# A change to a kernel

A Trainium2 kernel in raw Bass. Each change is traced through the code before it is run; then its result is given, and at the end why.

## The inputs

From the reference program:

~~~python
kernel_name = 'mk_macaron_d1_jaxref_r8_69a2a2'
_drawn_inputs = setup_inputs
def setup_inputs(seed: int=0):
    np.random.seed(seed)
    _w = jnp.asarray
    def _L0_attn_setup():
        import jax, jax.numpy as jnp
        import numpy as np
        COSINE_SIM_SCALE = 8.0
        LN_EPS = 1e-05
        HEADS = 8
        def _l2norm(t, eps=1e-12):
            return t * jax.lax.rsqrt(jnp.sum(t * t, axis=-1, keepdims=True) + eps)
        key = jax.random.key(seed)
        k1, k2, k3 = jax.random.split(key, 3)
        b, n, dim = (2, 256, 128)
        inner = 64
        return {'x': jax.random.normal(k1, (b, n, dim), dtype=jnp.float32), 'ln_w': jnp.ones((dim,), dtype=jnp.float32), 'ln_b': jnp.zeros((dim,), dtype=jnp.float32), 'w_qkv': jax.random.normal(k2, (dim, 3 * inner), dtype=jnp.float32) * 0.02, 'w_out': jax.random.normal(k3, (inner, dim), dtype=jnp.float32) * 0.02}
    _L0_attn_in = _L0_attn_setup()
    def _L0_ffn_setup():
        import jax, jax.numpy as jnp
        import numpy as np
        TEMPERATURE = 0.5
        CAPACITY_FACTOR = 1.25
        TOP_K = 1
        key = jax.random.key(seed)
        ks = jax.random.split(key, 5)
        B, S, D, H, E = (4, 256, 128, 256, 8)
        s = 0.02
        return {'x': jax.random.normal(ks[0], (B, S, D), jnp.float32), 'gate_w': jax.random.normal(ks[1], (E, D), jnp.float32) * s, 'gate_b': jnp.zeros((E,), jnp.float32), 'rms_w': jnp.ones((E,), jnp.float32), 'w1': jax.random.normal(ks[2], (E, D, H), jnp.float32) * s, 'b1': jnp.zeros((E, H), jnp.float32), 'w2': jax.random.normal(ks[3], (E, H, D), jnp.float32) * s, 'b2': jnp.zeros((E, D), jnp.float32)}
    _L0_ffn_in = _L0_ffn_setup()
    _d = {'L0_attn_x': _L0_attn_in['x'], 'L0_attn_ln_w': _L0_attn_in['ln_w'], 'L0_attn_ln_b': _L0_attn_in['ln_b'], 'L0_attn_w_qkv': _L0_attn_in['w_qkv'], 'L0_attn_w_out': _L0_attn_in['w_out'], 'L0_ffn_gate_w': _L0_ffn_in['gate_w'], 'L0_ffn_gate_b': _L0_ffn_in['gate_b'], 'L0_ffn_rms_w': _L0_ffn_in['rms_w'], 'L0_ffn_w1': _L0_ffn_in['w1'], 'L0_ffn_b1': _L0_ffn_in['b1'], 'L0_ffn_w2': _L0_ffn_in['w2'], 'L0_ffn_b2': _L0_ffn_in['b2']}
    _x0 = _d['L0_attn_x']
    _d['L0_attn_x'] = jax.random.normal(jax.random.fold_in(jax.random.key(seed), 1), (2, 1024, 128), dtype=_x0.dtype)
    del _x0
    return _d
def setup_inputs(seed=0):
    import zlib
    import numpy as np
    out = dict(_drawn_inputs(seed))
    spreads = {'L0_attn_ln_w': (1.0, 0.6),
     'L0_attn_ln_b': (0.0, 0.8),
     'L0_ffn_gate_b': (0.0, 0.8),
     'L0_ffn_rms_w': (1.0, 0.6),
     'L0_ffn_b1': (0.0, 0.1),
     'L0_ffn_b2': (0.0, 0.1)}
    factors = {'L0_attn_w_qkv': 4.813, 'L0_attn_w_out': 4.617, 'L0_ffn_gate_w': 8.0}
    for name, (base, spread) in spreads.items():
        noise = np.random.default_rng([zlib.crc32(name.encode()), seed]).standard_normal(out[name].shape)
        drawn = base * np.exp(spread * noise) if base else spread * noise
        out[name] = jnp.asarray(drawn.astype(out[name].dtype))
    for name, factor in factors.items():
        out[name] = (out[name] * factor).astype(out[name].dtype)
    return out
~~~

## The kernel

This version passes the check below. Parts that the changes do not touch are left out, as marked.

~~~python
from contextlib import ExitStack
import concourse.bass as bass
import numpy as np
from concourse import mybir
from concourse.alu_op_type import AluOpType as ALU
P = 128
BATCH, SEQ, DIM = 2, 1024, 128
TOKENS = BATCH * SEQ
TILES = TOKENS // P
GROUP_TILES = 4
GROUP = GROUP_TILES * P
GROUPS = TOKENS // GROUP
EXPERTS, HIDDEN = 8, 256
CHUNKS = EXPERTS * HIDDEN // P
WEIGHT_PARTS = 4
PART = CHUNKS * P // WEIGHT_PARTS
WARM_UP = 12
LAG = 3
RING = 4
# ... lines 20 to 35 left out
LAST = GROUPS - 1
# ... lines 37 to 52 left out
COL_B1, COL_LNW, COL_LNB, COL_GATE = 0, CHUNKS, CHUNKS + 1, CHUNKS + 2
SMALL = CHUNKS + 2 + EXPERTS
# ... lines 55 to 60 left out
def build(nc, x, ln_w, ln_b, w_qkv, w_out, gate_w, gate_b, rms_w, w1, b1, w2, b2, out):
# ... lines 62 to 68 left out
    with ctx:
# ... lines 70 to 73 left out
        x_sb = sb("x_sb", [P, TILES, DIM])
# ... lines 75 to 77 left out
        w_raw = sb("w_raw", [P, 2 * CHUNKS * P])
        w1_raw, w2_raw = w_raw[:, 0:CHUNKS * P], w_raw[:, CHUNKS * P:2 * CHUNKS * P]
        w1_hi = sb("w1_hi", [P, CHUNKS * P], f32r)
        w1_lo = sb("w1_lo", [P, CHUNKS * P], f32r)
        w2_hi = sb("w2_hi", [P, CHUNKS * P], f32r)
        w2_lo = sb("w2_lo", [P, CHUNKS * P], f32r)
        h = sb("h", [P, RING, GROUP])
        h_hi = sb("h_hi", [P, RING, GROUP], f32r)
        h_lo = sb("h_lo", [P, RING, GROUP], f32r)
# ... lines 87 to 147 left out
        gate_mm, gate_logits_done, gate_self, gate_rms_done, gate_shifted, gate_tanh_done, gate_ready = (
            sem(n) for n in ("gate_mm", "gate_logits_done", "gate_self", "gate_rms_done", "gate_shifted", "gate_tanh_done",
                             "gate_ready"))
        up_done, gelu_done, h_hi_done, split_done, down_done = (
            sem(n) for n in ("up_done", "gelu_done", "h_hi_done", "split_done", "down_done"))
        cols_zero = sem("cols_zero")
        y_evac, y_t, resid = sem("y_evac"), sem("y_t"), sem("resid")
        qkv_mm, qkv_copied, sq_done, seed_done, newton_done, qkn_done, hi16_done, stack_done, stack_t, qT_done, kT_done = (
            sem(n) for n in ("qkv_mm", "qkv_copied", "sq_done", "seed_done", "newton_done", "qkn_done", "hi16_done",
                             "stack_done", "stack_t", "qT_done", "kT_done"))
        scores_done, exp_done, mask_done, pv_done = (sem(n) for n in ("scores_done", "exp_done", "mask_done", "pv_done"))
        v_zero = sem("v_zero")
        o_copied, rden_done, o_scaled_done, o_ready = sem("o_copied"), sem("rden_done"), sem("o_scaled_done"), sem("o_ready")
        o_zero = sem("o_zero")
        job_filled, job_emptied = sem("job_filled"), sem("job_emptied")
        units = [(b, qg, quad) for b in range(BATCH) for qg in range(Q_GROUPS) for quad in range(QUADS)]
        steps = []
        for u, (b, qg, quad) in enumerate(units):
            items = score_items(qg)
            for k, item in enumerate(items):
                for pair in range(2):
                    steps.append(dict(unit=u, b=b, qg=qg, quad=quad, pair=pair, item=item, first=(k == 0),
                                      last=(k == len(items) - 1), local=k,
                                      diagonal=any(kt >= GROUP_TILES * qg for kt, *_ in item)))
        masks_until, n_masks = [], 0
        for st in steps:
            n_masks += len(st["item"]) if st["diagonal"] else 0
            masks_until.append(n_masks)
        quad_steps = len(steps) // 2
        quads_until_unit = [max(i for i, st in enumerate(steps) if st["unit"] == u) // 2 + 1 for u in range(len(units))]
        last_quad = [n - 1 for n in quads_until_unit]
        halves = ((0, 1), (2, 3))
        SEED_OPS = 4
        pairs = len(units) // QUADS
        first_of_pair = [0] + [quads_until_unit[QUADS * i - 1] for i in range(1, pairs)]
        q1, q2, q3 = first_of_pair[1:]
        jobs = [(q1, "ln", LAST), (q1 + 1, "project", (0, 0)), (q1 + 2, "project", (0, 1)),
                (q1 + 5, "qkv", 0), (q1 + 6, "qkv", 1), (q1 + 7, "q_stack", LAST - 1), (q1 + 8, "k_stack", LAST - 1),
                (q1 + 12, "q_stack", LAST), (q2 + 1, "k_stack", LAST),
                (q2 + 4, "project", (1, 0)), (q2 + 5, "project", (1, 1)),
                (q3 + 1, "project", (2, 0)), (q3 + 2, "project", (2, 1)), (q3 + 5, "ffn_ln", 0),
                (quad_steps, "project", (pairs - 1, None))]
        assert len({at for at, *_ in jobs}) == len(jobs)
        job_number = {(kind, arg): n for n, (_, kind, arg) in enumerate(jobs)}
        def score_set(s):
            return s % 2 if s < 4 else (s - 2) % S_SETS
        def set_reader(s):
            return s - 2 if s in (2, 3) else None if s == 4 or s < 2 else s - S_SETS
        def output_bank(pair):
            return 7 - pair % 2
        def job_bank(n):
            at = jobs[n][0]
            return 13 - output_bank(steps[2 * min(at, quad_steps - 1)]["unit"] // QUADS)
        def pair_of_job(n):
            return steps[2 * min(jobs[n][0], quad_steps - 1)]["unit"] // QUADS
        def v_part(quad):
            return slice(SPREAD * quad, SPREAD * quad + HEAD_DIM)
        def v_of(tiles, quad):
            return v_ones[:, tiles, 4 * quad:4 * quad + 4, v_part(quad)]
# ... lines 207 to 212 stand in the diff
            return first * F + here if layer == 0 else second * F + (first - second) * GROUPS + here
        def ffn_groups(eng, layer, group):
            group(0)
            if layer == 0:
                for g in range(1, GROUPS - 1):
                    group(g)
            else:
                with eng.Fori(1, GROUPS - 1) as g:
                    group(g)
            group(GROUPS - 1)
        def schedule(layer, g):
            if not isinstance(g, int):
                return AT
            return AT_ZERO if (layer, g) == (0, 0) else AT_LAST if (layer, g) == (0, LAST) else AT_THIRD if (layer, g) == (0, 2) else AT_FIRST if (layer, g) == (1, 0) else AT
        def v_columns(qkv, quad):
            at = 2 * INNER + INNER // QUADS * quad
            return qkv[:, :, at:at + INNER // QUADS].rearrange("p t (h d) -> p t h d", h=4)
        def zero_fill(eng, tiles, done):
            eng.memset(v_ones[:, tiles, 0:4, HEAD_DIM + 1:ROW], 0.0).then_inc(done, 1)
            eng.memset(v_ones[:, tiles, 4:8, 0:SPREAD], 0.0).then_inc(done, 1)
            eng.memset(v_ones[:, tiles, 4:8, SPREAD + HEAD_DIM + 1:ROW], 0.0).then_inc(done, 1)
        def qkv_banks(p):
            return (BANK_LN, BANK_QT) if p == LAST - 1 else (BANK_QT, BANK_KT)
        def stack_words(stack):
            return stack[:, :, :].rearrange("p h r -> p (h r)").bitcast(f32)
        def newton_steps(p):
            return 3 if p >= LAST - 1 else 4
        def newton_until(p):
            return 3 * sum(newton_steps(i) for i in range(p + 1))
        def inverse_lengths(eng, p, rounds=range(3)):
            eng.wait_ge(seed_done, SEED_OPS * p + SEED_OPS)
            for step in rounds:
                done = newton_until(p - 1) + newton_steps(p) * step
                if done:
                    eng.wait_ge(newton_done, done)
                eng.tensor_tensor(newton[:, :, :], rnorm[:, :, :], rnorm[:, :, :], ALU.mult).then_inc(newton_done, 1)
                eng.wait_ge(newton_done, done + 1)
                eng.tensor_tensor(newton[:, :, :], newton[:, :, :], ss[:, :, :], ALU.mult).then_inc(newton_done, 1)
                eng.wait_ge(newton_done, done + 2)
                if newton_steps(p) == 3:
                    eng.scalar_tensor_tensor(rnorm[:, :, :], newton[:, :, :], 1.5, rnorm[:, :, :], ALU.subtract,
                                             ALU.mult).then_inc(newton_done, 1)
                else:
                    eng.tensor_scalar(newton[:, :, :], newton[:, :, :], 1.0, -1.5, ALU.mult, ALU.add).then_inc(newton_done, 1)
                    eng.wait_ge(newton_done, done + 3)
                    eng.tensor_tensor(rnorm[:, :, :], rnorm[:, :, :], newton[:, :, :], ALU.mult).then_inc(newton_done, 1)
        def low_features(eng, g):
            part = ds(g * GROUP, GROUP)
            eng.tensor_tensor(xT_lo[:, part], xf[:, FFN, :], xT_hi[:, part].bitcast(f32), ALU.subtract).then_inc(xT_ready, 1)
        def unit_vectors(eng, p):
            if p < LAST:
                eng.wait_ge(qkv_copied, p + 1)
            else:
                eng.wait_ge(job_emptied, job_number["qkv", 1] + 1)
            if p:
                eng.wait_ge(stack_done, 2 * p)
            eng.wait_ge(newton_done, newton_until(p))
            for which in range(2):
                eng.tensor_tensor(
                    qkn[:, which, :, :].rearrange("p (t h) d -> p t h d", t=GROUP_TILES),
                    qk_raw[:, :, INNER * which:INNER * which + INNER].rearrange("p t (h d) -> p t h d", h=HEADS),
                    rnorm[:, :, HEADS * which:HEADS * which + HEADS].unsqueeze(3)
                    .to_broadcast([P, GROUP_TILES, HEADS, HEAD_DIM]), ALU.mult).then_inc(qkn_done, 1)
        def high_parts():
# ... lines 277 to 280 left out
        def low_parts(eng, p):
            eng.wait_ge(hi16_done, 2 * p + 2)
            for stack, which, at in ((q_stack, 0, 2 * HEAD_DIM), (k_stack, 1, HEAD_DIM)):
                eng.tensor_tensor(stack[:, :, at:at + HEAD_DIM], qkn[:, which, :, :], stack[:, :, 0:HEAD_DIM],
# ... lines 285 to 287 left out
        def _(sp):
# ... lines 289 to 299 left out
            sp.dma_start(small[0:CHUNKS, :], b1.rearrange("e (c p) -> (e c) p", p=P)).then_inc(small_in, 16)
            sp.dma_start(small[CHUNKS:CHUNKS + 1, :], ln_w.unsqueeze(0)).then_inc(small_in, 16)
            sp.dma_start(small[CHUNKS + 1:CHUNKS + 2, :], ln_b.unsqueeze(0)).then_inc(small_in, 16)
            sp.dma_start(small[CHUNKS + 2:SMALL, :], gate_w).then_inc(small_in, 16)
# ... lines 304 to 320 left out
            for g in range(GROUPS):
                for tiles in (halves if g == LAST else (range(GROUP_TILES),)):
                    t0, t1 = 4 * g + tiles[0], 4 * g + tiles[-1] + 1
                    sp.wait_ge(resid, GROUP_TILES * GROUPS + t1)
# ... lines 325 to 327 left out
        def _(pe):
# ... lines 329 to 340 left out
            def gate_product(F):
                pe.wait_ge(xf_done[FFN], F + 1)
                pe.wait_ge(gate_logits_done, F)
                if isinstance(F, int) and F == 0:
# ... lines 345 to 350 left out
            def up(layer, F, c, g):
                n = CHUNKS * F + c
                if not (isinstance(n, int) and n < RING):
                    pe.wait_ge(gelu_done, n - RING + 1)
                bank = ps[:, BANK_H + c % RING, :]
                w = slice(P * c, P * c + P)
                cols_g = ds(g * GROUP, GROUP)
                starts = isinstance(n, int) and n < CHUNKS and c % 4 == 0
                if c == 0:
                    if layer == 1 and isinstance(g, int) and g == 0:
# ... lines 361 to 372 left out
            def down(layer, F, c):
                starts = isinstance(F, int) and F == 0 and c % 4 == 0
                w = slice(P * c, P * c + P)
                y = ps[:, BANK_Y, :]
                if vector_rounds(layer, c, F):
                    pe.wait_ge(h_hi_done, rounded_until(layer, F, c))
                else:
                    pe.wait_ge(gelu_done, CHUNKS * F + c + 1)
                if starts:
                    pe.wait_ge(w2_hi_ready, c // 4 + 1)
                pe.matmul(y, w2_hi[:, w], h_hi[:, c % RING, :], start=(c == 0), stop=False)
                if starts:
                    pe.wait_ge(w2_ready, c // 4 + 1)
                pe.matmul(y, w2_lo[:, w], h_hi[:, c % RING, :], start=False, stop=False)
                pe.wait_ge(split_done, CHUNKS * F + c + 1)
                pe.matmul(y, w2_hi[:, w], h_lo[:, c % RING, :], start=False, stop=(c == CHUNKS - 1)).then_inc(down_done, 1)
# ... lines 389 to 399 left out
            def ffn_group(layer, g):
                F = GROUPS * layer + g
                last = isinstance(g, int) and g == LAST
                first = isinstance(g, int) and g == 0
                operands = layer == 0
                at = schedule(layer, g)
                for c in range(CHUNKS):
                    if c:
                        down(layer, F, c)
                    if c + LAG < CHUNKS:
                        up(layer, F, c + LAG, g)
                    elif not last:
                        up(layer, F + 1, c + LAG - CHUNKS, g + 1)
# ... lines 413 to 428 left out
                    if c == at["ln_transpose"] and not last:
                        if layer or not first:
                            pe.wait_ge(resid, GROUP_TILES * F)
                        ln_transpose(FFN, F + 1, max(g - 1, 0) if layer == 0 else LAST)
                    if operands and g >= 1 and c == at["att_transpose"]:
                        pe.wait_ge(resid, GROUP_TILES * F)
# ... lines 435 to 437 left out
                    if operands and last and c == at["first_scores"]:
                        pe.wait_ge(qT_done, 1)
                        pe.wait_ge(kT_done, 1)
                        pe.wait_ge(gelu_done, CHUNKS * GROUPS - 2)
                        scores(0)
                    if operands and last and c >= at["att_qkv"]:
                        if c == at["att_qkv"]:
                            pe.wait_ge(gelu_done, CHUNKS * GROUPS)
# ... lines 446 to 490 left out
            def pv(k):
# ... lines 492 to 495 left out
                opens, closes = st["first"] and st["quad"] == 0, st["last"] and st["quad"] == QUADS - 1
                if opens and pair == 0:
                    pe.wait_ge(kT_done, LAST - 1)
                if opens and pair == 1:
                    pe.wait_ge(resid, GROUP_TILES * GROUPS)
# ... lines 501 to 513 left out
            def fill(n):
# ... lines 515 to 524 left out
                elif kind in ("ln", "ffn_ln"):
# ... lines 526 to 529 left out
                elif kind == "qkv":
# ... lines 531 to 533 left out
                elif kind == "project":
# ... lines 535 to 539 left out
            def keep_busy(times):
                for _ in range(times):
                    pe.matmul(ps[:, BANK_H + RING - 1, 0:P], ones[:, :], ones[:, :], start=True, stop=True)
# ... lines 543 to 554 left out
            for c in range(LAG):
# ... lines 556 to 560 left out
            for k in range(quad_steps + PV_LAG):
# ... lines 562 to 579 left out
                if k >= PV_LAG:
                    if k == quad_steps + PV_LAG - 1:
                        for c in range(LAG):
# ... lines 583 to 597 left out
        def _(act):
# ... lines 599 to 617 left out
            def copy_qkv(p):
# ... lines 619 to 624 left out
                for half, qkv in qkv_halves(p):
                    for quad in range(QUADS):
                        last = nc.scalar.activation(v_of(slice(4 * p + 2 * half, 4 * p + 2 * half + 2), quad),
                                                    v_columns(qkv, quad), ACT.Copy)
                last.then_inc(qkv_copied, 1)
# ... lines 630 to 643 left out
            def gelu(layer, F, c):
                n = CHUNKS * F + c
                act.wait_ge(up_done, n + 1)
                slot = c % RING
                bias = cols[:, COL_B1 + c:COL_B1 + c + 1]
                if not (isinstance(n, int) and n < RING):
                    act.wait_ge(split_done, n - RING + 1)
                    act.wait_ge(down_done, n - RING + 1)
                first = nc.scalar.activation(h[:, slot, :], ps[:, BANK_H + slot, :], ACT.Gelu, bias=bias)
                if not vector_rounds(layer, c, F):
                    nc.scalar.activation(h_hi[:, slot, :], ps[:, BANK_H + slot, :], ACT.Gelu, bias=bias).then_inc(gelu_done, 1)
                else:
                    first.then_inc(gelu_done, 1)
# ... lines 657 to 664 left out
            def evacuate_y(F):
                act.wait_ge(down_done, CHUNKS * F + CHUNKS)
                if not (isinstance(F, int) and F == 0):
                    act.wait_ge(y_t, F)
                at_end = isinstance(F, int) and F == 2 * GROUPS - 1
# ... lines 670 to 673 left out
            def ffn_group(layer, g):
                F = GROUPS * layer + g
                last = isinstance(g, int) and g == GROUPS - 1
                first = isinstance(g, int) and g == 0
                operands = layer == 0
                at = schedule(layer, g)
                for c in range(CHUNKS):
                    if layer == 0 and first and c in (2, 5):
                        weight_hi(2 + c // 5)
                    if operands and last and c == CHUNKS - LAG:
                        nc.scalar.activation(table_use[:, 1:2], ones[:, 0:1], ACT.Exp)
                        exp_scores(0)
                    if operands and last and c == CHUNKS - LAG + 1:
                        exp_scores(1)
                        exp_scores(2)
                    if c == CHUNKS - 1:
                        evacuate_y(F)
                    if c + LAG < CHUNKS:
                        gelu(layer, F, c + LAG)
                    elif not last:
                        gelu(layer, F + 1, c + LAG - CHUNKS)
                    if operands and g >= 2:
# ... lines 696 to 701 left out
                        if c == at["k_copy"] and not last:
# ... lines 703 to 705 left out
                    if c == at["ln_copy"] and not last:
# ... lines 707 to 733 left out
            for c in range(LAG):
# ... lines 735 to 737 left out
        def _(dve):
# ... lines 739 to 743 left out
            def wait_stats(kind, n):
                dve.wait_ge(bn_done[kind], GROUP_TILES * n + GROUP_TILES)
                dve.wait_ge(rstd_done[kind], n)
            def aggregate(kind, tiles=range(GROUP_TILES)):
                for i in tiles:
                    dve.bn_aggr(mean_var[:, kind, i, :], bn_part[:, kind, i, :]).then_inc(mv_done[kind], 1)
            def normalise(kind, n, g, tiles=range(GROUP_TILES), jobs_before=0):
                dve.wait_ge(rstd_done[kind], n + 1)
                dve.wait_ge(ln_t[kind], n - jobs_before)
                for i in tiles:
                    dve.tensor_scalar(xn[:, kind, i, :], x_tile(g, i), mean_var[:, kind, i, 0:1], rstd[:, kind, i:i + 1],
                                      ALU.subtract, ALU.mult).then_inc(xn_done[kind], 1)
            def per_tile(v):
                return v.unsqueeze(2).to_broadcast([P, GROUP_TILES, EXPERTS])
            def per_expert(v):
                return v.unsqueeze(1).to_broadcast([P, GROUP_TILES, EXPERTS])
            def gate_logits(F):
                dve.wait_ge(gate_mm, F + 1)
                dve.transpose(gate_rows[:, :, :].rearrange("p t r -> p (t r)"),
                              ps[:, BANK_GATE, 0:GROUP_TILES * ROW]).then_inc(gate_logits_done, 1)
                dve.wait_ge(gate_logits_done, F + 1)
                dve.tensor_tensor(logits[:, :, :], gate_rows[:, :, 0:EXPERTS], per_expert(gate_b_row[:, :]), ALU.add).then_inc(gate_self, 1)
                dve.wait_ge(gate_self, 7 * F + 1)
                dve.tensor_tensor(gate_tmp[:, :, :], logits[:, :, :], logits[:, :, :], ALU.mult).then_inc(gate_self, 1)
                dve.wait_ge(gate_self, 7 * F + 2)
                dve.tensor_reduce(gate_ms[:, :], gate_tmp[:, :, :], AX.X, ALU.add).then_inc(gate_self, 1)
                dve.wait_ge(gate_self, 7 * F + 3)
                dve.tensor_scalar(gate_ms[:, :], gate_ms[:, :], 1.0 / EXPERTS, RMS_EPS, ALU.mult, ALU.add).then_inc(gate_self, 1)
            def gate_shift(F):
                dve.wait_ge(gate_rms_done, F + 1)
                dve.tensor_tensor(gate_tmp[:, :, :], logits[:, :, :], per_tile(gate_rms[:, :]), ALU.mult).then_inc(gate_self, 1)
                dve.wait_ge(gate_self, 7 * F + 5)
                dve.tensor_tensor(logits[:, :, :], gate_tmp[:, :, :], per_expert(rms_w_row[:, :]), ALU.mult).then_inc(gate_self, 1)
                dve.wait_ge(gate_self, 7 * F + 6)
                dve.tensor_reduce(gate_max[:, :], logits[:, :, :], AX.X, ALU.max).then_inc(gate_self, 1)
                dve.wait_ge(gate_self, 7 * F + 7)
                dve.tensor_tensor(gate_tmp[:, :, :], logits[:, :, :], per_tile(gate_max[:, :]), ALU.subtract).then_inc(gate_shifted, 1)
            def gate_weight(F):
                dve.wait_ge(gate_tanh_done, F + 1)
                dve.tensor_scalar(gate_tanh[:, :, :], gate_tanh[:, :, :], 1.0, None, ALU.add).then_inc(gate_ready, 1)
                dve.wait_ge(gate_ready, 5 * F + 1)
                dve.reciprocal(logits[:, :, :], gate_tanh[:, :, :]).then_inc(gate_ready, 1)
                dve.wait_ge(gate_ready, 5 * F + 2)
                dve.tensor_reduce(gate_sum[:, :], logits[:, :, :], AX.X, ALU.add).then_inc(gate_ready, 1)
                dve.wait_ge(gate_ready, 5 * F + 3)
                dve.tensor_scalar(gate_sum[:, :], gate_sum[:, :], 4e-6, 2.0 - 2e-6 * EXPERTS, ALU.mult, ALU.add).then_inc(gate_ready, 1)
                dve.wait_ge(gate_ready, 5 * F + 4)
                dve.reciprocal(gate_half[:, :], gate_sum[:, :]).then_inc(gate_ready, 1)
            def split(layer, F, c):
                n = CHUNKS * F + c
                slot = c % RING
                dve.wait_ge(gelu_done, n + 1)
# ... lines 796 to 802 stand in the diff
            def residual(F, g, tiles=range(GROUP_TILES), bank=BANK_YT, transposed=1):
                dve.wait_ge(y_t, F + transposed)
                dve.wait_ge(gate_ready, 5 * F + 5)
                for i in tiles:
                    xi = x_tile(g, i)
                    dve.scalar_tensor_tensor(xi, ps[:, bank, P * i:P * i + P], gate_half[:, i:i + 1], xi,
                                             ALU.mult, ALU.add).then_inc(resid, 1)
            def square_sums(p):
                dve.wait_ge(sq_done, 2 * p + 2)
                if p:
                    dve.wait_ge(newton_done, newton_until(p - 1))
                dve.tensor_reduce(ss[:, :, :].rearrange("p t h -> p (t h)"),
                                  sq[:, :, :].rearrange("p t (h d) -> p (t h) d", d=HEAD_DIM), AX.X, ALU.add).then_inc(seed_done, 1)
            def guesses(p):
                done = SEED_OPS * p
                dve.wait_ge(seed_done, done + 1)
                dve.tensor_scalar(ss[:, :, :], ss[:, :, :], L2_EPS, 0.5, ALU.add, ALU.mult).then_inc(seed_done, 1)
                dve.wait_ge(seed_done, done + 2)
                dve.tensor_scalar(seed[:, :, :], ss[:, :, :].bitcast(mybir.dt.int32), 1, None,
                                  ALU.arith_shift_right).then_inc(seed_done, 1)
                dve.wait_ge(seed_done, done + 3)
                if p:
                    dve.wait_ge(qkn_done, 2 * p)
                dve.tensor_scalar(rnorm[:, :, :].bitcast(mybir.dt.int32), seed[:, :, :], -1.0, float(0x5F3759DF - (1 << 22)),
                                  ALU.mult, ALU.add).then_inc(seed_done, 1)
            def copy_k(p):
                dve.wait_ge(stack_t, p + 1)
                dve.tensor_copy(kT[:, :, GROUP * p:GROUP * p + GROUP],
                                ps[:, BANK_KT, :].bitcast(f16).rearrange("p (a q) -> p a q", a=QUADS)).then_inc(kT_done, 1)
            def copy_qkv(p):
                dve.wait_ge(qkv_mm, p + 1)
                dve.wait_ge(qkn_done, 2 * p)
                halves_qkv = [ps[:, bank, 0:384].rearrange("p (t c) -> p t c", t=2) for bank in qkv_banks(p)]
                for half, qkv in enumerate(halves_qkv):
                    dve.tensor_copy(qk_raw[:, 2 * half:2 * half + 2, :], qkv[:, :, 0:2 * INNER])
                for half, qkv in enumerate(halves_qkv):
                    for quad in range(QUADS):
                        last = dve.tensor_copy(v_of(slice(4 * p + 2 * half, 4 * p + 2 * half + 2), quad), v_columns(qkv, quad))
                last.then_inc(qkv_copied, 1)
            def own_squares(p):
                if p == LAST:
                    dve.wait_ge(job_emptied, job_number["qkv", 1] + 1)
                else:
                    dve.wait_ge(qkv_copied, p + 1)
                dve.tensor_tensor(sq[:, :, :], qk_raw[:, :, :], qk_raw[:, :, :], ALU.mult).then_inc(sq_done, 2)
            def stacks(p):
                dve.wait_ge(qkn_done, 2 * p + 2)
                if p == LAST:
                    dve.wait_ge(job_filled, job_number["k_stack", p - 1] + 1)
                else:
                    dve.wait_ge(stack_t, p)
                for dst, which in high_parts():
                    dve.tensor_copy(dst, twice(which)).then_inc(hi16_done, 1)
                low_parts(dve, p)
            def copy_q(p):
                dve.wait_ge(stack_t, p + 1)
                dve.tensor_copy(qT[:, :, GROUP * p:GROUP * p + GROUP],
                                ps[:, BANK_QT, :].bitcast(f16).rearrange("p (a q) -> p a q", a=QUADS)).then_inc(qT_done, 1)
            def ffn_group(layer, g):
                F = GROUPS * layer + g
                last = isinstance(g, int) and g == LAST
                first = isinstance(g, int) and g == 0
                operands = layer == 0
                at = schedule(layer, g)
                second, third = (layer == 0 and g == i for i in (1, 2))
                for c in range(CHUNKS):
                    if c == at["ln_aggregate"] and not last and not third:
                        wait_stats(FFN, F + 1)
                    if c + LAG < CHUNKS:
                        split(layer, F, c + LAG)
                    elif not last:
                        split(layer, F + 1, c + LAG - CHUNKS)
                    if layer == 0 and first:
                        if c in (0, 3, 6):
                            down_weight_low(1 + c // 3)
                        if c in (1, 5):
                            weight_parts(2 + c // 5)
                    if second and c in at["next_stats"]:
                        dve.wait_ge(x_in[g + 2], 16)
                        stats(FFN, g + 2, halves[at["next_stats"].index(c)])
                    if second and c == at["next_aggregate"]:
                        wait_stats(FFN, F + 2)
                        aggregate(FFN)
                    if not last and not third:
                        if c == at["ln_stats"][0]:
                            if layer == 0:
                                dve.wait_ge(x_in[g + 1], 16)
                            stats(FFN, g + 1, halves[0])
                        if c == at["ln_stats"][1]:
                            stats(FFN, g + 1, halves[1])
                        if c == at["ln_aggregate"]:
                            aggregate(FFN)
                    if not last:
                        for half in range(2):
                            if c == at["ln_normalise"][half]:
                                normalise(FFN, F + 1, g + 1, halves[half], jobs_before=layer)
                    for half in range(2):
                        if c == at["residual"][half] and not first:
                            residual(F - 1, g - 1, halves[half])
                    if operands and g >= 1:
                        for half in range(2):
                            if c == at["att_stats"][half]:
                                stats(ATT, g - 1, halves[half])
                        if c == at["att_aggregate"]:
                            wait_stats(ATT, g - 1)
                            aggregate(ATT)
                        for half in range(2):
                            if c == at["att_normalise"][half]:
                                normalise(ATT, g - 1, g - 1, halves[half])
                    if operands and g >= 2:
                        if c == at["qk_sums"]:
                            square_sums(g - 2)
                        if c == at["qk_guesses"]:
                            guesses(g - 2)
                        if c == at["q_copy"]:
                            copy_q(g - 2)
                    if operands and last and c == CHUNKS - 1:
                        copy_k(g - 2)
                        copy_qkv(g - 1)
                        own_squares(g - 1)
                        square_sums(g - 1)
                        guesses(g - 1)
                    if layer == 1 and first:
                        if c == 0:
                            output(pairs - 1)
                        if c == 3:
                            empty(len(jobs) - 1)
                        if c == 4:
                            dve.wait_ge(job_emptied, len(jobs))
                    if c == at["ln_low"] and not last:
                        dve.wait_ge(hi_done, F + 2 - layer)
                        low_features(dve, g + 1)
                    if c == at["gate_logits"]:
                        if layer == 0 and g == 0:
                            dve.wait_ge(rows_in, 32)
                        gate_logits(F)
                    if c == at["gate_shift"]:
                        gate_shift(F)
                    if c == at["gate_weight"]:
                        gate_weight(F)
            def first_stats(F):
                stats(FFN, 0, range(GROUP_TILES))
                wait_stats(FFN, F)
                aggregate(FFN)
            def first_halves():
                for half, landed in enumerate((x_in_first, x_in[0])):
                    dve.wait_ge(landed, 16)
                    stats(FFN, 0, halves[half])
                    dve.wait_ge(bn_done[FFN], 2 * half + 2)
                    aggregate(FFN, halves[half])
            def weight_high(k):
                part = slice(PART * k, PART * k + PART)
                dve.wait_ge(w1_in[k], 16)
                dve.tensor_copy(w1_hi[:, part], w1_raw[:, part]).then_inc(w1_hi_ready, 1)
            def weight_low(k):
                part = slice(PART * k, PART * k + PART)
                dve.wait_ge(w1_hi_ready, k + 1)
# ... lines 960 to 987 left out
            def empty(n):
# ... lines 989 to 994 left out
                elif kind == "k_stack":
                    dve.tensor_copy(kT[:, :, GROUP * arg:GROUP * arg + GROUP], bank.bitcast(f16).rearrange("p (a q) -> p a q", a=QUADS)).then_inc(job_emptied, 1)
                elif kind == "ln":
# ... lines 998 to 1000 left out
                elif kind == "qkv":
# ... lines 1002 to 1005 left out
                    for quad in range(QUADS):
                        last = dve.tensor_copy(v_of(slice(t0, t0 + 2), quad), v_columns(qkv, quad))
                    last.then_inc(job_emptied, 1)
                elif kind == "ffn_ln":
# ... lines 1010 to 1013 left out
                elif kind == "project":
# ... lines 1015 to 1039 left out
            for c in range(LAG):
# ... lines 1041 to 1043 left out
            dve.wait_ge(resid, GROUP_TILES * GROUPS)
# ... lines 1045 to 1047 left out
            inverse_lengths(dve, LAST - 1)
            normalise(ATT, LAST, LAST)
            for n, (at, kind, arg) in enumerate(jobs[:-1]):
                if n == 0 or pair_of_job(n) != pair_of_job(n - 1):
                    output(pair_of_job(n) - 1)
                if kind == "ffn_ln":
                    normalise(FFN, GROUPS, 0)
                empty(n)
                if kind == "ln":
                    unit_vectors(dve, LAST - 1)
                if (kind, arg) == ("project", (0, 1)):
                    stacks(LAST - 1)
                    dve.wait_ge(job_emptied, n + 1)
                    first_stats(GROUPS)
                if (kind, arg) == ("qkv", 1):
                    own_squares(LAST)
                    square_sums(LAST)
                if (kind, arg) == ("q_stack", LAST - 1):
                    guesses(LAST)
                if (kind, arg) == ("k_stack", LAST - 1):
                    inverse_lengths(dve, LAST)
                    unit_vectors(dve, LAST)
                    stacks(LAST)
                if kind == "ffn_ln":
                    dve.wait_ge(job_emptied, n + 1)
                    low_features(dve, 0)
            dve.wait_ge(job_emptied, len(jobs) - 1)
            for c in range(LAG):
                split(1, GROUPS, c)
            ffn_groups(nc.vector, 1, lambda g: ffn_group(1, g))
            residual(2 * GROUPS - 1, LAST, halves[0])
            residual(2 * GROUPS - 1, LAST, halves[1], BANK_YT_LAST, transposed=2)
        @block.gpsimd
        def _(pool):
            def power(dst, src):
                return pool.tensor_tensor(dst, src, neg_half[:, 0:1].to_broadcast([P, GROUP_TILES]), ALU.pow)
            def add_eps(kind, src):
                pool.tensor_tensor(var_eps[:, kind, :], src, ln_eps[:, 0:1].to_broadcast([P, GROUP_TILES]),
                                   ALU.add).then_inc(var_done[kind], 1)
            def ln_once(n):
                pool.wait_ge(mv_done[FFN], GROUP_TILES * n + GROUP_TILES)
                add_eps(FFN, mean_var[:, FFN, :, 1])
                pool.wait_ge(var_done[FFN], n + 1)
                pool.wait_ge(xn_done[FFN], GROUP_TILES * n)
                power(rstd[:, FFN, :], var_eps[:, FFN, :]).then_inc(rstd_done[FFN], 1)
            def ln_twice(n):
                pool.wait_ge(mv_done[ATT], GROUP_TILES * n + GROUP_TILES)
                pool.tensor_scalar(var_eps[:, ATT, :], mean_var[:, ATT, :, 1], 1.0 + LN_EPS, LN_EPS * LN_EPS,
                                   ALU.mult, ALU.add).then_inc(var_done[ATT], 1)
                pool.wait_ge(var_done[ATT], n + 1)
                pool.wait_ge(xn_done[ATT], GROUP_TILES * n)
                power(rstd[:, ATT, :], var_eps[:, ATT, :]).then_inc(rstd_done[ATT], 1)
# ... lines 1100 to 1108 stand in the diff
                if layer == 0 and g >= 2:
                    inverse_lengths(pool, g - 2)
                    unit_vectors(pool, g - 2)
                    ln_twice(g - 1)
                if layer == 0 and g == LAST:
                    low_parts(pool, g - 2)
# ... lines 1115 to 1123 stand in the diff
            pool.wait_ge(const_self, 3)
            pool.affine_select(ident[:, :], ones[:, :], [[1, P]], ALU.is_equal, 0.0, base=0,
                               channel_multiplier=-1).then_inc(const_ready, 1)
            pool.memset(stack_words(q_stack), 0.0).then_inc(const_self, 1)
            pool.memset(stack_words(k_stack), 0.0).then_inc(const_self, 1)
            pool.memset(wout_sb[:, :], 0.0).then_inc(const_self, 1)
            for quad in range(QUADS):
                one = SPREAD * quad + HEAD_DIM
                pool.memset(v_ones[:, :, 4 * quad:4 * quad + 4, one:one + 1], 1.0).then_inc(const_self, 1)
            zero_fill(pool, slice(TILES // 2, TILES), const_self)
            pool.wait_ge(mv_done[FFN], 2)
            pool.tensor_tensor(var_eps[:, FFN, 0:2], mean_var[:, FFN, 0:2, 1], ln_eps[:, 0:1].to_broadcast([P, 2]),
                               ALU.add).then_inc(var_first, 1)
            pool.wait_ge(var_first, 1)
            pool.tensor_tensor(rstd[:, FFN, 0:2], var_eps[:, FFN, 0:2], neg_half[:, 0:1].to_broadcast([P, 2]),
                               ALU.pow).then_inc(rstd_first, 1)
            pool.wait_ge(mv_done[FFN], 4)
            pool.tensor_tensor(var_eps[:, FFN, 2:4], mean_var[:, FFN, 2:4, 1], ln_eps[:, 0:1].to_broadcast([P, 2]),
                               ALU.add).then_inc(var_done[FFN], 1)
            pool.wait_ge(var_done[FFN], 1)
            pool.tensor_tensor(rstd[:, FFN, 2:4], var_eps[:, FFN, 2:4], neg_half[:, 0:1].to_broadcast([P, 2]),
                               ALU.pow).then_inc(rstd_done[FFN], 1)
            pool.wait_ge(w2_hi_ready, 1)
# ... lines 1147 to 1152 stand in the diff
            for g in range(1, GROUPS):
                ffn_group(0, g)
            for s, st in enumerate(steps):
                if not st["diagonal"]:
                    continue
                pool.wait_ge(exp_done, s + 1)
                for _, _, _, at in st["item"]:
                    region = probs[:, s % P_SLOTS, :, at:at + P]
                    pool.affine_select(region, region, [[0, 2], [1, P]], ALU.is_ge, 0.0, base=0,
                                       channel_multiplier=-1).then_inc(mask_done, 1)
                if s == 5:
# ... lines 1164 to 1169 stand in the diff
def kernel(**inputs):
    import concourse.bacc as bacc
    from concourse.bass_utils import run_bass_kernel_spmd
    nc = bacc.Bacc("TRN2", target_bir_lowering=False, num_devices=1)
    arrays, args = {}, []
    for name in _INPUTS:
        a = np.ascontiguousarray(inputs[name])
        arrays[f"in_{name}"] = a
        args.append(nc.dram_tensor(f"in_{name}", a.shape, mybir.dt.from_np(a.dtype), kind="ExternalInput").ap())
    out = nc.dram_tensor("out_x", (BATCH, SEQ, DIM), mybir.dt.float32, kind="ExternalOutput").ap()
    build(nc, *args, out)
    return run_bass_kernel_spmd(nc, [arrays], core_ids=[0]).results[0]["out_x"]
~~~

## The check

Each version is built for the chip and then run in the instruction-level simulator with its race detector on. The run must end, and the outputs must be finite and agree with the reference within bounds. A version can fail by a data race, a semaphore race, a deadlock, NaN or inf, wrong values, a read of memory that it has not written, or a refusal by the build. The simulator fills memory that was never written with NaN and refuses most reads of bytes that still belong to an earlier tile. The race detector takes semaphore waits and drains, with what follows from them, as order. Queue order serves between TensorE's matmuls and transposes, except in the row-tile case below; on another engine it does not order a compute instruction's write after an earlier compute instruction's read, whatever the distance. It also counts as data races, when nothing orders them, two engines on one PSUM bank and 32-partition quadrant, reads included; two matmuls from different row tiles of one tiling mode into one bank and quadrant; and two Pool instructions in which different Q7 cores both read or both write the same 16 partitions, the cores being counted from each operand's start partition. A wait on an engine's compute instruction covers its earlier compute instructions. Most reads of SBUF or PSUM bytes last written under another tensor's name are refused, padding included.

## Change 1, to the kernel above

~~~diff
--- before.py
+++ after.py
@@ -207,6 +207,8 @@
         def vector_rounds(layer, c, F):
             ends = isinstance(F, int) and F == 2 * GROUPS - 1 and c == CHUNKS - 1
             return c in VECTOR_ROUNDS[layer] and not ends
+        def pool_rounds(layer, g):
+            return layer == 1 or (isinstance(g, int) and g < 2)
         def rounded_until(layer, F, c):
             first, second = (len(chunks) for chunks in VECTOR_ROUNDS)
             here = sum(i <= c for i in VECTOR_ROUNDS[layer])
@@ -796,7 +798,8 @@
                 if not (isinstance(n, int) and n < RING):
                     dve.wait_ge(down_done, n - RING + 1)
                 if vector_rounds(layer, c, F):
-                    dve.tensor_copy(h_hi[:, slot, :], h[:, slot, :]).then_inc(h_hi_done, 1)
+                    if not pool_rounds(layer, F):
+                        dve.tensor_copy(h_hi[:, slot, :], h[:, slot, :]).then_inc(h_hi_done, 1)
                     dve.wait_ge(h_hi_done, rounded_until(layer, F, c))
                 dve.tensor_tensor(h_lo[:, slot, :], h[:, slot, :], h_hi[:, slot, :].bitcast(f32),
                                   ALU.subtract).then_inc(split_done, 1)
@@ -1100,9 +1103,35 @@
             def gate_root(F):
                 pool.wait_ge(gate_self, 7 * F + 4)
                 power(gate_rms[:, :], gate_ms[:, :]).then_inc(gate_rms_done, 1)
+            def round_high(layer, F, c):
+                n = CHUNKS * F + c
+                if not vector_rounds(layer, c, F):
+                    return
+                pool.wait_ge(gelu_done, n + 1)
+                if not (isinstance(n, int) and n < RING):
+                    pool.wait_ge(down_done, n - RING + 1)
+                pool.tensor_copy(h_hi[:, c % RING, :], h[:, c % RING, :]).then_inc(h_hi_done, 1)
+            def rounding_group(layer, F, g, last):
+                next_dve = layer == 0 and g == 1
+                for c in range(CHUNKS):
+                    if c + LAG < CHUNKS:
+                        round_high(layer, F, c + LAG)
+                    elif not last and not next_dve:
+                        round_high(layer, F + 1, c + LAG - CHUNKS)
+                    if c == 4 and not last:
+                        ln_once(F + 1)
+                    if c == 7:
+                        gate_root(F)
+                    if c == 8 and next_dve:
+                        ln_twice(0)
+                if next_dve:
+                    ln_once(F + 2)
             def ffn_group(layer, g):
                 F = GROUPS * layer + g
                 last = isinstance(g, int) and g == LAST
+                if pool_rounds(layer, g):
+                    rounding_group(layer, F, g, last)
+                    return
                 third = layer == 0 and g == 2
                 if not last and not third:
                     ln_once(F + 1)
@@ -1115,9 +1144,6 @@
                 gate_root(F)
                 if third:
                     low_parts(pool, g - 2)
-                if layer == 0 and g == 1:
-                    ln_twice(g - 1)
-                    ln_once(F + 2)
             pool.memset(ones[:, :], 1.0).then_inc(const_self, 1)
             pool.memset(neg_half[:, :], -0.5).then_inc(const_self, 1)
             pool.memset(ln_eps[:, :], LN_EPS).then_inc(const_self, 1)
@@ -1147,6 +1173,8 @@
             pool.wait_ge(xn_done[FFN], GROUP_TILES)
             pool.tensor_tensor(w2_lo[:, 0:PART], w2_raw[:, 0:PART], w2_hi[:, 0:PART].bitcast(f32),
                                ALU.subtract).then_inc(w2_ready, 1)
+            for c in range(LAG):
+                round_high(0, 0, c)
             ffn_group(0, 0)
             pool.wait_ge(const_ready, 1)
             pool.tensor_copy(ident16[:, :], ident[:, :]).then_inc(const_ready, 1)
@@ -1164,6 +1192,8 @@
                     ln_twice(LAST)
                 if s == 2 * last_quad[3] + 1:
                     ln_once(GROUPS)
+            for c in range(LAG):
+                round_high(1, GROUPS, c)
             ffn_groups(nc.gpsimd, 1, lambda g: ffn_group(1, g))
 _INPUTS = ["L0_attn_x", "L0_attn_ln_w", "L0_attn_ln_b", "L0_attn_w_qkv", "L0_attn_w_out", "L0_ffn_gate_w", "L0_ffn_gate_b",
            "L0_ffn_rms_w", "L0_ffn_w1", "L0_ffn_b1", "L0_ffn_w2", "L0_ffn_b2"]
~~~

### Trace

1. The hunks in order.
 - Hunk 1 adds `pool_rounds(layer, g)`: true for all of layer 1, and for g = 0, 1 of layer 0.
 - Hunk 2: in `split`, the DVE copy into `h_hi` with `h_hi_done` +1 is skipped when `pool_rounds(layer, F)`; the wait on `h_hi_done` stays.
 - Hunk 3 adds `round_high` (Pool copies `h` to `h_hi`, waits `gelu_done` and `down_done`, increments `h_hi_done`) and `rounding_group`, with `ln_once` at c = 4, `gate_root` at c = 7 and `ln_twice(0)` at c = 8.
 - Hunk 4 drops the g = 1 tail `ln_twice(g - 1)`, `ln_once(F + 2)`.
 - Hunks 5 and 6 add three `round_high` calls before each layer's Pool groups.

2. Are the same chunks rounded exactly once? `split` passes F where Pool passes g. In layer 0, F = g, so F = 0, 1 are Pool's and F = 2, 3 are DVE's. In layer 1 the function returns True before looking at its argument.
 - Prelude: Pool rounds chunks 0, 1, 2 of F = 0. Group 0, c = 0..12 rounds 3..15; c = 13..15 rounds chunks 0..2 of F = 1.
 - Group 1, c = 0..12 rounds 3..15 of F = 1. At c = 13, `not next_dve` is false, so Pool skips F = 2, whose `split` makes its copies on DVE.
 - Layer 1: the second prelude covers F = 4 chunks 0..2. Groups inside `Fori(1, GROUPS - 1)` cover the rest and look ahead to F + 1; the last group (integer g = 3) has no look-ahead.
 - Chunk 15 of F = 7: `vector_rounds` returns false for Pool, DVE, ACT and PE alike, since `F == 2 * GROUPS - 1` is an integer there.
 Each chunk has one producer.

3. Can two engines' increments of `h_hi_done` meet one wait? For F = 0, 1 Pool is the sole incrementer, in chunk order. Every DVE split of such a chunk runs `dve.wait_ge(h_hi_done, rounded_until(layer, F, c))`, so before DVE's first own increment (F = 2) DVE has waited for Pool's last. Switching back: Pool's `round_high(1, GROUPS, c)` waits `gelu_done` of n = 64 or above. That gelu waits `up_done`, and the `up` is issued on PE after `down` of chunk 63, which waited for `split_done` 64. TensorE matmuls complete in program order, by the Trainium skill's TensorE page. So DVE's layer 0 increments precede Pool's layer 1 ones. No ambiguous value remains.

4. Is `h` or `h_hi` raced, taking n = 21, slot 1?
 - `h` is written by ACT, whose `first.then_inc(gelu_done, 1)` makes 22; Pool waits 22. Read ordered.
 - `h_hi` slot 1 was last read by PE's `down` for n = 17, and by DVE's split of 17. Pool waits `down_done` 18; PE's third matmul follows `pe.wait_ge(split_done, CHUNKS * F + c + 1)`, so both reads are covered. If ACT wrote the old `h_hi`, that write precedes its `gelu_done`.
 - ACT's next write of `h` slot 1 (n = 25) waits `split_done` 22; split 21 waited for Pool's copy, which covers Pool's read.
 - PE's first read in `down` waits `h_hi_done` at the same count.
 For n < 4 there is no earlier occupant, matching the integer test.

5. Is the copy legal on GPSIMD? `h` and `h_hi` are SBUF tensors, so the PSUM ban does not apply. The output dtype is f32r, as in Pool's `w2_lo` subtract, so the write carries the dtype that the matmul reads. `h_lo` is formed from the actual `h_hi`, so `h_hi + h_lo` still represents `h`. The Trainium skill's GPSIMD page warns that consecutive Pool instructions do not form a barrier between cores; here every operand starts at partition 0, and no copy reads the preceding copy's output.

6. Does moving the LN work alter its order? Originally g = 1 ran `ln_once(2)`, `gate_root(1)`, `ln_twice(0)`, `ln_once(3)`. Now the same four come in that order with copies between; each helper keeps its own waits. Group 0 and layer 1 keep `ln_once` then `gate_root`. `ident16` moves later: it now follows rounding of F = 1 chunks 0..2. Its visible dependent family, the stack transposes, belongs to groups 2 and on, so that delay does not block the chunks it follows.

7. Can Pool's first copies block the start? They follow `pool.wait_ge(w2_hi_ready, 1)` and `xn_done[FFN]` 4, then `w2_lo`. Group 0 on ACT does `weight_hi(2)` and `(3)` only, so the first part's rounding lies outside that loop, in unprinted lines. Chunk 0's `down` needs the same `w2_hi_ready` 1. DVE's `normalise` for group 0 supplies the features for the first `up`, so `xn_done` 4 precedes all gelus. No printed cycle.

8. Does in-order Pool deadlock at `if c == 4 and not last`? Pool has by then rounded through chunk 7 and waits `mv_done[FFN]` for F + 1. DVE runs `split` of c + 3 before its aggregate. With the aggregate at c = 4 or less, DVE needs splits only through chunk 7, all supplied. A later aggregate would need chunk 8 or beyond, a cycle if a chunk up to that one is in `VECTOR_ROUNDS`. The `AT` tables and `VECTOR_ROUNDS` are left out, so the place cannot be fixed. One bound is visible: layer F + 1 normalise, transpose, `ln_copy` and `ln_low` must all fit before PE's `up` of the next group at c = 13, which favours an early aggregate.

9. The opposite direction: DVE waits in `normalise` for `rstd_done` while Pool rounds chunk 7. Pool then needs gelu 7, which waits for `up` 7; PE issues that after `down` 4, which needs `split_done` through chunk 4. DVE at index c has split through c + 3, so c = 1 or later supplies split 4. Closed, as far as the prints show.

10. The same test for `gate_root` at c = 7: Pool has rounded through 10, and needs `gate_self` 7F + 4 from `gate_logits`, safe if that sits at c = 7 or less. For `ln_twice(0)` at c = 8: rounded through 11, needs the ATT aggregate at c = 8 or less. At the end of group 1, `ln_once(3)` needs `next_aggregate`; all of F = 1 is rounded and F = 2's copies are DVE's own, so DVE reaches it without Pool. There is thus no cycle there. The constants 7, 8 in the other two rest on the unprinted tables.

11. Register form in the loop: n = 16F + c is a register expression, so `isinstance` is false and the `down_done` wait is issued. `layer == 0 and g == 1` stops before comparing the register. For g = 1, c = 0: n = 83, waits 84 and 80, as DVE's split has.

12. Weighing: race, semaphore and value suspicions close on printed lines. The riskiest new access is Pool's write of `h_hi[:, c % RING, :]`, closed by `pool.wait_ge(down_done, n - RING + 1)`. The remaining risk is a slot-ring cycle if a schedule table puts an aggregate or the gate logits later than Pool's constants; nothing printed shows one. The forecast is a pass, with deadlock as the alternative.

Verdict before the run: it passes the check (chance of passing: 75 in 100).

### Result

The version failed with a data race.

~~~text
RaceCondition: Single-core race (core 0)
READ(x_sb) without proper synchronization with prior op WRITE(x_sb) which is DVE instruction #86, but this READ is only synchronized with DVE instructions through #85.
Prior Instruction I-3216 : DVE TensorScalarPtr wait:S[gate_ready]>=5 out=[dt.float32@x_sb_set+256:[[2048, 128], [1, 128]]] in=[dt.float32@ps_set+2816:[[4096, 128], [1, 128]], dt.float32@gate_half_set+2:[[4, 128], [1, 1]], dt.float32@x_sb_set+256:[[2048, 128], [1, 128]]] op0=AluOpType.mult reverse0=False op1=AluOpType.add reverse1=False apply_transpose=False is_tensor_scalar_addr=False is_scalar_tensor_tensor=True is_tensor_tensor_scan=False negate_second_output=False  update:S[resid]++1
Current Instruction I-3237 : DVE BNStats out=[dt.float32@bn_part_set+36:[[48, 128], [1, 6]]] in=[dt.float32@x_sb_set+256:[[2048, 128], [1, 128]]]  update:S[bn_done_att]++1
~~~

## Trying a fix

The prior DVE instruction is `residual(0, 0, halves[1])`: offset 256 is tile 2 of group 0. The current one is the ATT BNStats of the same tile, issued by `stats(ATT, g - 1, ...)` in group 1. DVE order is known only through #85, and the write is #86. Before the change, `split` on a vector-rounded chunk incremented `h_hi_done` itself and waited for it, which also covered every earlier DVE instruction. With Pool copying, that wait names Pool's work only; the way back through PE and ACT lags about four chunks. A repair has to give DVE a wait on its own work at each chunk taken over by Pool. Waiting for `split_done` after the subtract does so for F = 0, 1 and all of layer 1.

~~~diff
--- before.py
+++ after.py
@@ -803,5 +803,7 @@
                     dve.wait_ge(h_hi_done, rounded_until(layer, F, c))
                 dve.tensor_tensor(h_lo[:, slot, :], h[:, slot, :], h_hi[:, slot, :].bitcast(f32),
-                                  ALU.subtract).then_inc(split_done, 1)
+                                   ALU.subtract).then_inc(split_done, 1)
+                if vector_rounds(layer, c, F) and pool_rounds(layer, F):
+                    dve.wait_ge(split_done, n + 1)
             def residual(F, g, tiles=range(GROUP_TILES), bank=BANK_YT, transposed=1):
                 dve.wait_ge(y_t, F + transposed)
~~~

The new wait is on an instruction DVE has just issued, so it adds no cycle, and its count n + 1 is the one PE uses. It orders everything up to that subtract before later DVE work, at least as much as the lost wait did at the same chunk. Pool keeps all its copies. The risk left is a fault hidden behind this one, chiefly a deadlock from Pool's constants 4, 7 and 8 against the left-out schedule tables. Chance of passing: 80 in 100.

The patched version passed the check.

The run confirms that the race is gone and that Pool's constants 4, 7 and 8 cause no deadlock; the patched version was not run on a chip. The patch cures the fault but adds more order than this race needs: DVE waits for its own subtract after every chunk that Pool rounds. "A repair has to give DVE a wait on its own work at each chunk" is too strong: one wait on `resid` before the ATT statistics would order this read. The message names one pair only, so it does not show whether other DVE accesses also relied on the lost wait.

## Why change 1 failed

The deciding rule is the check's own: DVE queue order does not order a read after an earlier DVE write, and a wait on an engine's compute instruction covers its earlier compute instructions. Before the change, DVE's wait on its own `tensor_copy` through `h_hi_done` protected the statistics. `VECTOR_ROUNDS` and the `AT` tables are left out, so the chunk whose wait stood between the residual and the statistics cannot be named; that there was one follows from the passes before the change and after the patch.

For a chip the case is unclear. The Trainium skill's VectorE page measured stale same-engine reads without a semaphore, but found that one intervening DVE op removes them. Here the tile 3 residual lies between. This pair was not run on a chip.

The trace in hindsight. Step 2 noted that DVE's copy moves to Pool, and steps 3 and 4 then tested only `h_hi_done`, `h` and `h_hi`. Step 12 closed with "race, semaphore and value suspicions close on printed lines", which is false for the race. No step listed the other DVE work that the retained `dve.wait_ge(h_hi_done, ...)` had covered.

The print shows `residual(F - 1, g - 1, halves[half])` incrementing `resid`, then `stats(ATT, g - 1, halves[half])` on the same tiles with no DVE wait on `resid` at the call. PE, by contrast, has `pe.wait_ge(resid, GROUP_TILES * F)`. Following the waits back from that read would have raised the suspicion.

Step 6 also called the stack transposes the "visible dependent family" of `ident16`, but no printed line reads `ident16`. Their place in "groups 2 and on" does have support, in `unit_vectors(pool, g - 2)` and `copy_q(g - 2)`, which stand under `g >= 2`. Step 2 also says that the groups inside `Fori(1, GROUPS - 1)` cover the rest of layer 1. They do not: `group(0)` and `group(GROUPS - 1)` stand outside the loop and round chunks of their own. The counts in steps 2, 8 and 11 hold on recount. The deadlock named as the alternative did not appear in either run, and the patched version keeps the same Pool constants.

To carry over. When an instruction moves to another engine but a wait on its semaphore stays behind, list every earlier read and write on the old engine that the self-wait used to cover, on unrelated buffers too. Then find another wait, or a drain, for each later access that conflicts with one of them.
